# Uniform DMA-semaphore wait formulas across peeled and looped iterations, with a starting credit for the output-store semaphores

A Trainium2 kernel in raw Bass, reviewed for correctness before it was run.

## The reference

~~~python
import numpy as np
import jax
import jax.numpy as jnp
def _softmax(x, axis=-1):
    return jax.nn.softmax(x, axis=axis)
def _gelu(x):
    return jax.nn.gelu(x, approximate=True)
def _silu(x):
    return jax.nn.silu(x)
def _sigmoid(x):
    return jax.nn.sigmoid(x)
def _layernorm(x, axis=-1, eps=1e-5):
    m = jnp.mean(x, axis=axis, keepdims=True)
    v = jnp.var(x, axis=axis, keepdims=True)
    return (x - m) / jnp.sqrt(v + eps)
def _scatter_add(tgt, idx, src, axis=0):
    return tgt.at[idx].add(src)
def _segment_sum(src, seg, n):
    return jax.ops.segment_sum(src, seg, n)
kernel_name = 'mk_metaformer_d1_conv_nhwc128_0a876b'
def setup_inputs(seed: int = 0):
    np.random.seed(seed)
    _w = jnp.asarray
    def _rec_inputs():
        import jax
        import jax.numpy as jnp
        _gk = jax.random.key(seed)
        x = -0.0003929 + 0.9999 * jax.random.normal(jax.random.fold_in(_gk, 1), (32, 64, 64, 128), jnp.float32)
        return x
    x = _rec_inputs()
    def _L0_conv_setup():
        import jax, jax.numpy as jnp
        import numpy as np
        HEADS = 4
        DIM_HEAD = 32
        DIM = HEADS * DIM_HEAD
        B, H, W, C = (32, 64, 64, 128)
        LN_EPS = 1e-05
        key = jax.random.key(seed)
        k0, k1, k2, k3, k4 = jax.random.split(key, 5)
        x = jax.random.normal(k0, (B, H, W, C), dtype=jnp.float32)
        w_qkv = jax.random.normal(k1, (C, DIM * 3), dtype=jnp.float32) * (1.0 / np.sqrt(C))
        w_out = jax.random.normal(k2, (DIM, C), dtype=jnp.float32) * (1.0 / np.sqrt(DIM))
        b_out = jax.random.normal(k3, (C,), dtype=jnp.float32) * 0.01
        ln_scale = jnp.ones((C,), dtype=jnp.float32)
        return {'x': x, 'w_qkv': w_qkv, 'w_out': w_out, 'b_out': b_out, 'ln_scale': ln_scale}
    _L0_conv_all = _L0_conv_setup()
    _L0_conv_in = {k: v for k, v in _L0_conv_all.items() if k in ('w_qkv', 'w_out', 'b_out', 'ln_scale', )}
    del _L0_conv_all
    def _L0_ffn_setup():
        import jax, jax.numpy as jnp
        import numpy as np
        B, N, D, C, E, K = (8, 8192, 128, 128, 8, 2)
        key = jax.random.key(seed)
        k0, k1, k2 = jax.random.split(key, 3)
        x = jax.random.normal(k0, (B, N, D), dtype=jnp.float32)
        router_w = jax.random.normal(k1, (D, E), dtype=jnp.float32) * 0.05
        router_b = jnp.zeros((E,), dtype=jnp.float32)
        expert_w = jax.random.normal(k2, (E, D, C), dtype=jnp.float32) * (1.0 / np.sqrt(D))
        expert_b = jnp.zeros((E, C), dtype=jnp.float32)
        return {'x': x, 'router_w': router_w, 'router_b': router_b, 'expert_w': expert_w, 'expert_b': expert_b}
    _L0_ffn_all = _L0_ffn_setup()
    _L0_ffn_in = {k: v for k, v in _L0_ffn_all.items() if k in ('router_w', 'router_b', 'expert_w', 'expert_b', )}
    del _L0_ffn_all
    return {
        "x": x,
        "L0_conv_w_qkv": _L0_conv_in["w_qkv"],
        "L0_conv_w_out": _L0_conv_in["w_out"],
        "L0_conv_b_out": _L0_conv_in["b_out"],
        "L0_conv_ln_scale": _L0_conv_in["ln_scale"],
        "L0_ffn_router_w": _L0_ffn_in["router_w"],
        "L0_ffn_router_b": _L0_ffn_in["router_b"],
        "L0_ffn_expert_w": _L0_ffn_in["expert_w"],
        "L0_ffn_expert_b": _L0_ffn_in["expert_b"],
    }
def reference(x, L0_conv_w_qkv, L0_conv_w_out, L0_conv_b_out, L0_conv_ln_scale, L0_ffn_router_w, L0_ffn_router_b, L0_ffn_expert_w, L0_ffn_expert_b):
    import jax
    import jax.numpy as jnp
    def _L0_conv_ref(x, w_qkv, w_out, b_out, ln_scale):
        import jax, jax.numpy as jnp
        import numpy as np
        HEADS = 4
        DIM_HEAD = 32
        DIM = HEADS * DIM_HEAD
        B, H, W, C = (32, 64, 64, 128)
        LN_EPS = 1e-05
        b, h, w, c = x.shape
        n = h * w
        qkv = jnp.einsum('bhwc,cf->bhwf', x, w_qkv)
        q, k, v = jnp.split(qkv, 3, axis=-1)
        q = q.reshape(b, n, HEADS, DIM_HEAD)
        k = k.reshape(b, n, HEADS, DIM_HEAD)
        v = v.reshape(b, n, HEADS, DIM_HEAD)
        q = jax.nn.softmax(q, axis=-1) * (1.0 / np.sqrt(DIM_HEAD))
        k = jax.nn.softmax(k, axis=1)
        v = v * (1.0 / n)
        context = jnp.einsum('bnhd,bnhe->bhde', k, v)
        out = jnp.einsum('bhde,bnhd->bnhe', context, q)
        out = out.reshape(b, h, w, DIM)
        out = jnp.einsum('bhwd,dc->bhwc', out, w_out) + b_out
        mu = jnp.mean(out, axis=-1, keepdims=True)
        var = jnp.mean(jnp.square(out - mu), axis=-1, keepdims=True)
        out = (out - mu) * jax.lax.rsqrt(var + LN_EPS) * ln_scale
        return out
    def _L0_ffn_ref(x, router_w, router_b, expert_w, expert_b):
        import jax, jax.numpy as jnp
        import numpy as np
        B, N, D, C, E, K = (8, 8192, 128, 128, 8, 2)
        router_probs = jax.nn.softmax(x @ router_w + router_b, axis=-1)
        top_p, top_i = jax.lax.top_k(router_probs, K)
        top_p = top_p / jnp.sum(top_p, axis=-1, keepdims=True)
        expert_out = jnp.einsum('bnd,edc->bnec', x, expert_w) + expert_b
        gathered = jnp.take_along_axis(expert_out, top_i[..., None], axis=2)
        return jnp.einsum('bnk,bnkc->bnc', top_p, gathered)
    def _gn(v, G=32, eps=1e-5):
        B_, H_, W_, C_ = v.shape
        g = v.reshape(B_, H_, W_, G, C_ // G)
        m = jnp.mean(g, axis=(1, 2, 4), keepdims=True)
        s = jnp.var(g, axis=(1, 2, 4), keepdims=True)
        return ((g - m) / jnp.sqrt(s + eps)).reshape(v.shape)
    def _ln_c(v, eps=1e-6):
        m = jnp.mean(v, axis=-1, keepdims=True)
        s = jnp.var(v, axis=-1, keepdims=True)
        return (v - m) / jnp.sqrt(s + eps)
    def _ln_t(v, eps=1e-5):
        m = jnp.mean(v, axis=-1, keepdims=True)
        s = jnp.var(v, axis=-1, keepdims=True)
        return (v - m) / jnp.sqrt(s + eps)
    def _to_tokens(v):
        B_, H_, W_, C_ = v.shape
        return v.reshape(B_, H_ * W_, C_)
    def _from_tokens(t, like):
        return t.reshape(like.shape)
    x = x + _L0_conv_ref(_ln_c(x), L0_conv_w_qkv, L0_conv_w_out, L0_conv_b_out, L0_conv_ln_scale)
    t = _to_tokens(x)
    t = t + _L0_ffn_ref(_ln_t(t), L0_ffn_router_w, L0_ffn_router_b, L0_ffn_expert_w, L0_ffn_expert_b)
    x = _from_tokens(t, x)
    return x
_drawn_inputs = setup_inputs
def setup_inputs(seed=0):
    import zlib
    import numpy as np
    out = dict(_drawn_inputs(seed))
    spreads = {'L0_conv_ln_scale': (1.0, 0.2),
     'L0_ffn_router_b': (0.0, 0.1),
     'L0_ffn_expert_b': (0.0, 0.1)}
    factors = {'L0_conv_w_qkv': 8.0, 'L0_conv_w_out': 8.0}
    for name, (base, spread) in spreads.items():
        noise = np.random.default_rng([zlib.crc32(name.encode()), seed]).standard_normal(out[name].shape)
        drawn = base * np.exp(spread * noise) if base else spread * noise
        out[name] = jnp.asarray(drawn.astype(out[name].dtype))
    for name, factor in factors.items():
        out[name] = (out[name] * factor).astype(out[name].dtype)
    return out
~~~

## The kernel before

This version passed the check below.

Parts that the change does not touch are left out, as marked.

~~~python
from contextlib import ExitStack
import concourse.bass as bass
from concourse import mybir
F32, F16, U32, I32 = mybir.dt.float32, mybir.dt.float16, mybir.dt.uint32, mybir.dt.int32
ALU = mybir.AluOpType
ACT = mybir.ActivationFunctionType
AX_X = mybir.AxisListType.X
R_MAX = bass.bass_isa.ReduceOp.max
P = 128
HEADS, DH = 4, 32
E = 8
T = 4
G = 8
TAIL = 2
W3 = 3 * P
KV = 2 * P + 4
HALF = E // 2
XS = 256.0
WS = 1024.0
LN_XS = 5.545177444479562
def at_least(eng, sem, value):
    if isinstance(value, int) and value < 1:
        return
    eng.wait_ge(sem, value)
def step_on(eng, going):
    eng.sem_inc(going, 1)
def metaformer_kernel(nc, x, w_qkv, w_out, b_out, ln_scale, router_w, router_b, expert_w, expert_b, out):
    B = x.shape[0]
    N = x.shape[1] * x.shape[2]
# ... lines 30 to 33 left out
    with ctx:
        def sb(name, shape, dt=F32):
            return ctx.enter_context(nc.sbuf_tensor(name, shape, dt))
        def ps(name, shape):
            return ctx.enter_context(nc.psum_tensor(name, shape, F32))
        def sem(name):
            return ctx.enter_context(nc.semaphore(name))
# ... lines 41 to 102 left out
        S = {n: sem("s_" + n) for n in names}
        xa_in = [sem(f"s_xa_in{r}") for r in range(4)]
        xc_in = [sem(f"s_xc_in{r}") for r in range(4)]
        y_out = [sem(f"s_y_out{r}") for r in range(2)]
        N_IN = 7
        block = ctx.enter_context(nc.Block())
# ... lines 109 to 127 left out
        def _(sp):
# ... lines 129 to 140 left out
            def iteration(i, has_a, has_c):
                for g in range(G):
                    n = i * G + g
                    if has_a:
                        at_least(sp, S["xn1"], n - 3)
                        sp.dma_start(xa[:, g % 4, :], x_v[i, g]).then_inc(xa_in[g % 4], 16)
                    if has_c:
                        at_least(sp, S["x2"], n - 3)
                        sp.dma_start(xc[:, g % 4, :], x_v[i - 1, g]).then_inc(xc_in[g % 4], 16)
            iterations(sp, iteration)
        @block.tensor
        def _(pe):
# ... lines 153 to 159 left out
            def experts(i, d, t):
                r = d % 2
                for half in range(2):
# ... lines 163 to 167 left out
                    if prev % 2 == 0:
                        at_least(pe, S["acc"], base * 16 + (prev // 2) * 4 + 4)
                    else:
                        at_least(pe, S["prod"], base * 4 + prev // 2 + 1)
                    w = slice(half * 512, half * 512 + 512)
                    hi, lo = x2h[:, r, t * P:(t + 1) * P], x2l[:, r, t * P:(t + 1) * P]
                    mm(unit_bank(u), hi, we_h[:, w], start=True, stop=False)
                    mm(unit_bank(u), hi, we_l[:, w], start=False, stop=False)
                    mm(unit_bank(u), lo, we_h[:, w], start=False, stop=True).then_inc(S["exps" if half else "expv"], 1)
            def turn_x2(i, g):
                n = i * G + g
                at_least(pe, S["xn2"], n + 1)
                at_least(pe, S["qtc"], n + 2 if g < G - 1 else n + 1)
                for t in range(T):
                    last = turn(t1, xn2, t)
# ... lines 183 to 201 left out
            def slot(i, g, has_a, has_c):
                n = i * G + g
                if has_a:
                    at_least(pe, S["xn1"], n + 1)
                    if g == 0:
                        at_least(pe, S["kall"], i)
                        at_least(pe, S["logit"], n)
                    else:
                        at_least(pe, S["logit"], n - 1)
                    at_least(pe, S["lo1"], n)
# ... lines 212 to 214 left out
                if has_c:
                    at_least(pe, S["qn"], n + 1)
                    at_least(pe, S["lo2"], n - 1 if g else n)
                    if g == 0:
                        at_least(pe, S["kcol"], i)
# ... lines 220 to 227 left out
                    at_least(pe, S["qtc"], n + 1)
                    at_least(pe, S["qsub"], n if has_a else B * G)
                    at_least(pe, S["kv"], n if has_a else B * G)
                    for t in range(T):
                        last = mm(o_ps[:, t * P:(t + 1) * P], qt[:, t * P:(t + 1) * P], mix[:, :], start=True, stop=True)
# ... lines 233 to 291 left out
                        experts(i, G - 2 + j, 2 + h)
            def iteration(i, has_a, has_c):
                for g in range(G):
                    slot(i, g, has_a, has_c)
                for j in range(TAIL):
                    tail(i, j, has_a, has_c)
            iterations(pe, iteration)
        @block.scalar
        def _(act):
            af = nc.scalar.activation
            nc.scalar.preload_act_table_set("natural_log_exp_and_others")
            act.wait_ge(S["const"], 4)
            act.wait_ge(S["rows"], 2)
            act.wait_ge(S["wsplit"], 8)
            def products(i, d, t):
                n = i * G + d
                at_least(act, S["gate"], n + 1)
                if t == 0:
                    at_least(act, S["ysum"], n - 1)
                at_least(act, S["exps"], n * T + t + 1)
                for e in range(HALF):
                    last = nc.scalar.activation(prod[:, d % 2, e, t * P:(t + 1) * P],
                                                unit_bank(2 * t + 1)[:, e * P:(e + 1) * P], ACT.Copy,
                                                scale=gate[:, d % 2, t, HALF + e:HALF + e + 1])
                last.then_inc(S["prod"], 1)
            def store(i, d):
                n = i * G + d
                at_least(act, S["y"], n + 1)
                act.dma_start(out_v[i - 1, d], y[:, d % 2, :]).then_inc(y_out[d % 2], 16)
            def rstd1_log(i, g):
                at_least(act, S["aggr1"], i * G + g + 1)
                at_least(act, S["xn1"], i * G + g)
                af(ln1[:, :], mv1[:, :, 1], ACT.Ln, bias=eps_ln2[:, 0:1]).then_inc(S["ln1"], 1)
            def rstd1_exp(i, g):
                act.wait_ge(S["ln1"], i * G + g + 1)
                af(rs1[:, :], ln1[:, :], ACT.Exp, bias=ln_xs[:, 0:1], scale=-0.5).then_inc(S["rs1"], 1)
            def split2(i, g):
                n = i * G + g
                at_least(act, S["x2t"], n + 1)
                at_least(act, S["expv"], (n - 1) * T)
                at_least(act, S["exps"], (n - 1) * T)
                nc.scalar.copy(x2h[0:P - 1, g % 2, :], t1[0:P - 1, :]).then_inc(S["hi2"], 1)
            def exp_gap(i, g):
                n = i * G + g
                at_least(act, S["gap"], n + 1)
                at_least(act, S["g2"], n)
                af(e2[:, :], gap[:, :], ACT.Exp, bias=zero_col[:, 0:1], scale=sigma[:, 2:3]).then_inc(S["e2"], 1)
            def slot(i, g, has_a, has_c):
                n = i * G + g
                if has_a:
                    if g == 0:
                        rstd1_log(i, 0)
                        rstd1_exp(i, 0)
                    at_least(act, S["x1t"], n + 1)
                    at_least(act, S["qkv"], n)
                    nc.scalar.copy(x1h[:, :], t0[:, :]).then_inc(S["hi1"], 1)
                if has_c:
                    at_least(act, S["qt"], n + 1)
                    at_least(act, S["o"], n)
                    nc.scalar.copy(qt[:, :], t1[:, :]).then_inc(S["qtc"], 1)
                    if g == 0:
                        act.wait_ge(S["cturn"], i)
                        nc.scalar.copy(cnt[:, :], t1[:, 0:P]).then_inc(S["cnt"], 1)
                    if g >= 2:
                        products(i, g - 2, 0)
                    at_least(act, S["o"], n + 1)
                    at_least(act, S["r3"], n)
                    nc.scalar.copy(os_[:, :], o_ps).then_inc(S["oc"], 1)
                if has_c and g >= 1:
                    split2(i, g - 1)
                if has_a and g < G - 1:
                    rstd1_log(i, g + 1)
                    if has_c and g >= 2:
                        products(i, g - 2, 1)
                    rstd1_exp(i, g + 1)
                elif has_c and g >= 2:
                    products(i, g - 2, 1)
                if has_c:
                    at_least(act, S["aggr3"], n + 1)
                    at_least(act, S["r3"], n)
                    af(ln3[:, :], mv3[:, :, 1], ACT.Ln, bias=eps_ln1[:, 0:1]).then_inc(S["ln3"], 1)
                if has_a:
                    at_least(act, S["qkv"], n + 1)
                    at_least(act, S["ctx"], n - G + 1)
                    nc.scalar.copy(kv[:, g, :, 0:2 * P], kv_ps).then_inc(S["kv"], 1)
                if has_c:
                    act.wait_ge(S["ln3"], n + 1)
                    af(rs3[:, :], ln3[:, :], ACT.Exp, bias=zero_col[:, 0:1], scale=-0.5).then_inc(S["rs3"], 1)
                    if g >= 1:
                        exp_gap(i, g - 1)
                    if g >= 2:
                        products(i, g - 2, 2)
                if has_a:
                    at_least(act, S["qsub"], n + 1)
                    af(qe[:, g, :], qe[:, g, :], ACT.Exp, bias=zero_col[:, 0:1], scale=sigma[:, 0:1]).then_inc(S["qexp"], 1)
                if has_c:
                    at_least(act, S["aggr2"], n + 1)
                    at_least(act, S["xn2"], n)
                    at_least(act, S["nmr2"], n)
                    af(ln2[:, :], mv2[:, :, 1], ACT.Ln, bias=eps_ln1[:, 0:1]).then_inc(S["ln2"], 1)
                    if g >= 2:
                        products(i, g - 2, 3)
                    act.wait_ge(S["ln2"], n + 1)
                    af(rs2[:, :], ln2[:, :], ACT.Exp, bias=ln_xs[:, 0:1], scale=-0.5).then_inc(S["rs2"], 1)
                    act.wait_ge(S["rs2"], n + 1)
                    at_least(act, S["nmr2"], n + 1)
                    at_least(act, S["x2t"], n)
                    for t in range(T):
                        last = af(xn2[:, t * P:(t + 1) * P], x2[:, g % 4, t * P:(t + 1) * P], ACT.Identity,
                                  bias=nmr2[:, t:t + 1], scale=rs2[:, t:t + 1])
                    last.then_inc(S["xn2"], 1)
                    if g >= 3:
                        store(i, g - 3)
            def tail(i, j, has_a, has_c):
                if has_c:
                    if j == 0:
                        split2(i, G - 1)
                    products(i, G - 2 + j, 0)
                if has_a and j == 0:
                    at_least(act, S["kspread"], i + 1)
                    at_least(act, S["ksub"], i * G)
                    nc.scalar.copy(kmax_all[:, :], t0[:, P:2 * P]).then_inc(S["kall"], 1)
                if has_c:
                    products(i, G - 2 + j, 1)
                    if j == 0:
                        exp_gap(i, G - 1)
                for h in range(4):
                    if has_a:
                        g = 4 * j + h
                        n = i * G + g
                        at_least(act, S["ksub"], n + 1)
                        af(ke[:, g % 2, :], ke[:, g % 2, :], ACT.Exp, bias=zero_col[:, 0:1], scale=sigma[:, 0:1]).then_inc(S["kexp"], 1)
                    if has_c and h < 2:
                        products(i, G - 2 + j, 2 + h)
                if has_c:
                    store(i, G - 3 + j)
            def iteration(i, has_a, has_c):
                for g in range(G):
                    slot(i, g, has_a, has_c)
                for j in range(TAIL):
                    tail(i, j, has_a, has_c)
                if has_c:
                    store(i, G - 1)
            iterations(act, iteration)
            for r in range(2):
                act.wait_ge(y_out[r], 16 * (B * G // 2))
        @block.gpsimd
        def _(pool):
            gp = nc.gpsimd
            gp.memset(ident[:, :], 0.0)
            gp.memset(ones[:, :], 1.0)
            gp.memset(zero_col[:, :], 0.0)
            gp.memset(one_col[:, :], 1.0)
            gp.memset(eps_ln1[:, :], 1e-5)
            gp.memset(eps_ln2[:, :], 1e-6)
            gp.memset(ln_xs[:, :], LN_XS)
            gp.memset(kv[:, :, :, 2 * P:KV], 1.0)
            gp.iota(expert_no_i[:, :, :], pattern=[[0, T], [1, E]], base=0, channel_multiplier=0).then_inc(S["const"], 1)
            pool.wait_ge(S["const"], 1)
            gp.tensor_copy(expert_no[:, :, :], expert_no_i[:, :, :]).then_inc(S["const"], 1)
            gp.affine_select(out=ident[:, :], in_=ident[:, :], compare_op=ALU.not_equal, fill=1.0, base=0,
                             pattern=[[-1, P]], channel_multiplier=1).then_inc(S["const"], 1)
            hm = head_mask[:, :].rearrange("p (h k) -> p h k", h=HEADS)
            gp.affine_select(out=hm, in_=ones[:, :].rearrange("p (h k) -> p h k", h=HEADS), compare_op=ALU.is_ge, fill=0.0,
                             base=0, pattern=[[-DH, HEADS], [0, DH]], channel_multiplier=1).then_inc(S["maskd"], 1)
            pool.wait_ge(S["maskd"], 1)
            gp.affine_select(out=hm, in_=hm, compare_op=ALU.is_ge, fill=0.0,
                             base=DH - 1, pattern=[[DH, HEADS], [0, DH]], channel_multiplier=-1).then_inc(S["const"], 1)
            pool.wait_ge(S["wmaxed"], 3)
            gp.partition_all_reduce(wgmax[:, 0:3], wmax[:, 0:3], P, R_MAX).then_inc(S["wall"], 1)
            for n in "qn x2 nmr2 gate ga gb ysum y".split():
                pool.sem_inc(S[n], G)
            def normalise_q(i, g):
                n = i * G + g
                at_least(pool, S["qr"], n - G + 1)
                at_least(pool, S["qt"], n)
                gp.tensor_tensor(qn[:, :].rearrange("p (h k) -> p h k", k=DH), qe[:, g, :].rearrange("p (h k) -> p h k", k=DH),
                                 qr[:, g, :].unsqueeze(2).to_broadcast([P, T * HEADS, DH]), ALU.mult).then_inc(S["qn"], 1)
            def normalise_x1(i, g):
                n = i * G + g
                at_least(pool, S["nm1"], n + 1)
                at_least(pool, S["rs1"], n + 1)
                at_least(pool, S["x1t"], n)
                step_on(pool, S["pool_go"])
                for t in range(T):
                    last = gp.tensor_scalar(xn1[:, t * P:(t + 1) * P], xa[:, g % 4, t * P:(t + 1) * P],
                                            nm1[:, t:t + 1], rs1[:, t:t + 1], ALU.add, ALU.mult)
                last.then_inc(S["xn1"], 1)
            def sum_experts(i, d):
                n, r = i * G + d, d % 2
                at_least(pool, S["acc"], n * 16 + 16)
                at_least(pool, S["prod"], n * 4 + 4)
                at_least(pool, S["y"], n)
                gp.tensor_tensor(spare[:, 0, :], prod[:, r, 0, :], prod[:, r, 1, :], ALU.add)
                gp.tensor_tensor(spare[:, 1, :], prod[:, r, 2, :], prod[:, r, 3, :], ALU.add).then_inc(S["ga"], 1)
                at_least(pool, S["ga"], n + 1)
                gp.tensor_tensor(spare[:, 0, :], spare[:, 0, :], spare[:, 1, :], ALU.add).then_inc(S["ysum"], 1)
                at_least(pool, S["ysum"], n + 1)
                k = i * G + d - G
                if isinstance(i, int):
                    k = (i - 1) * (G // 2) + d // 2
                    if k > 0:
                        pool.wait_ge(y_out[r], 16 * k)
                else:
                    pool.wait_ge(y_out[r], (i - 1) * (16 * (G // 2)) + 16 * (d // 2))
                gp.tensor_tensor(y[:, r, :], spare[:, 0, :], acc[:, r, :], ALU.add).then_inc(S["y"], 1)
            def mix_gates(i, g):
                n = i * G + g
                at_least(pool, S["oh"], n + 1)
                at_least(pool, S["g2"], n + 1)
                spread = lambda v: v[:, :].unsqueeze(2).to_broadcast([P, T, E])
                gp.tensor_tensor(oh1[:, :, :], oh1[:, :, :], spread(g1), ALU.mult)
                gp.tensor_tensor(oh2[:, :, :], oh2[:, :, :], spread(g2), ALU.mult).then_inc(S["gb"], 1)
                at_least(pool, S["gb"], n + 1)
                at_least(pool, S["acc"], n * 16 - 16)
                at_least(pool, S["prod"], n * 4 - 4)
                gp.tensor_tensor(gate[:, g % 2, :, :], oh1[:, :, :], oh2[:, :, :], ALU.add).then_inc(S["gate"], 1)
            def residual(i, g):
                n = i * G + g
                at_least(pool, S["r3"], n + 1)
                if isinstance(i, int):
                    pool.wait_ge(xc_in[g % 4], 16 * (2 * (i - 1) + g // 4 + 1))
                else:
                    pool.wait_ge(xc_in[g % 4], i * 32 + (16 * (g // 4 + 1) - 32))
                at_least(pool, S["acc"], n * 16 - 48)
                at_least(pool, S["xn2"], n - 3)
                gp.tensor_tensor(x2[:, g % 4, :], res[:, :], xc[:, g % 4, :], ALU.add).then_inc(S["x2"], 1)
            def slot(i, g, has_a, has_c):
                n = i * G + g
                if has_a and g == 0:
                    normalise_x1(i, 0)
                if has_c and g < G - 1:
                    normalise_q(i, g + 1)
                if has_c and g >= 3:
                    sum_experts(i, g - 3)
                if has_a and g < G - 1:
                    normalise_x1(i, g + 1)
                if has_c:
                    residual(i, g)
                    if g >= 1:
                        mix_gates(i, g - 1)
                    at_least(pool, S["rs2"], n + 1)
                    at_least(pool, S["nm2"], n + 1)
                    at_least(pool, S["xn2"], n)
                    gp.tensor_tensor(nmr2[:, :], nm2[:, :], rs2[:, :], ALU.mult).then_inc(S["nmr2"], 1)
            def tail(i, j, has_a, has_c):
                for h in range(4):
                    if has_a:
                        g = 4 * j + h
                        n = i * G + g
                        if g == 0:
                            at_least(pool, S["kall"], i + 1)
                            at_least(pool, S["kmax"], n + G)
                        at_least(pool, S["kv"], n + 1)
                        at_least(pool, S["ctx"], n - 1)
                        gp.tensor_tensor(ke[:, g % 2, :].rearrange("p (t c) -> p t c", t=T), kv[:, g, :, 0:P],
                                         kmax_all[:, :].unsqueeze(1).to_broadcast([P, T, P]), ALU.subtract).then_inc(S["ksub"], 1)
                    if has_c and h == 0 and j == 0:
                        mix_gates(i, G - 1)
                    if has_c and h == 2:
                        sum_experts(i, G - 3 + j)
            def iteration(i, has_a, has_c):
                for g in range(G):
                    slot(i, g, has_a, has_c)
                for j in range(TAIL):
                    tail(i, j, has_a, has_c)
                if has_a:
                    normalise_q(i + 1, 0)
                if has_c:
                    sum_experts(i, G - 1)
            iterations(pool, iteration)
        @block.vector
        def _(dve):
            v = nc.vector
            v.memset(x2h[96:P, :, :], XS).then_inc(S["rows"], 1)
            v.memset(x2l[96:P, :, :], 0.0).then_inc(S["rows"], 1)
            dve.wait_ge(S["w_in"], 16 * 8)
            v.tensor_tensor(we[:, :], we[:, :], we_last[:, :], ALU.subtract).then_inc(S["wsplit"], 1)
            v.tensor_tensor(wr[:, :], wr[:, :], wr_last[:, :], ALU.subtract).then_inc(S["wsplit"], 1)
            dve.wait_ge(S["w_cast"], 32)
            for k, w in enumerate((wq, we, wr)):
                v.tensor_reduce(wmax[:, k:k + 1], w[:, :], op=ALU.max, axis=AX_X, apply_absolute_value=True).then_inc(S["wmaxed"], 1)
            v.tensor_reduce(mean_w[:, 0:1], wo[:, :], op=ALU.add, axis=AX_X)
            v.tensor_reduce(mean_w[:, 1:2], bo[:, :], op=ALU.add, axis=AX_X).then_inc(S["wscaled"], 1)
            dve.wait_ge(S["wscaled"], 1)
            v.tensor_scalar(mean_w[:, :], mean_w[:, :], 1.0 / P, None, ALU.mult).then_inc(S["wscaled"], 1)
            dve.wait_ge(S["wscaled"], 2)
            v.tensor_scalar(wo[:, :], wo[:, :], mean_w[:, 0:1], None, ALU.subtract).then_inc(S["centred"], 1)
            v.tensor_scalar(bo[:, :], bo[:, :], mean_w[:, 1:2], 1.0 / HEADS, ALU.subtract, ALU.mult).then_inc(S["centred"], 1)
            dve.wait_ge(S["wall"], 1)
            v.tensor_scalar(wgmax[:, 0:3], wgmax[:, 0:3], 1e-30, None, ALU.max).then_inc(S["wscaled"], 1)
            dve.wait_ge(S["wscaled"], 3)
            v.reciprocal(wscale[:, 0:3], wgmax[:, 0:3]).then_inc(S["wscaled"], 1)
            v.tensor_scalar(sigma[:, 0:3], wgmax[:, 0:3], 1.0 / (WS * XS), None, ALU.mult).then_inc(S["wscaled"], 1)
            dve.wait_ge(S["wscaled"], 5)
            for k, w in enumerate((wq, we, wr)):
                v.tensor_scalar(w[:, :], w[:, :], wscale[:, k:k + 1], WS, ALU.mult, ALU.mult).then_inc(S["wscaled"], 1)
            dve.wait_ge(S["wscaled"], 8)
            for w, hi in ((wq, wq_h), (we, we_h), (wr, wr_h)):
                v.tensor_copy(hi[:, :], w[:, :]).then_inc(S["wsplit"], 1)
            dve.wait_ge(S["wsplit"], 5)
            for w, hi, lo in ((wq, wq_h, wq_l), (we, we_h, we_l), (wr, wr_h, wr_l)):
                v.tensor_tensor(lo[:, :], w[:, :], hi[:, :], ALU.subtract).then_inc(S["wsplit"], 1)
            dve.wait_ge(S["const"], 4)
            v.tensor_scalar(head_mask[:, :], head_mask[:, :], sigma[:, 0:1], DH ** -0.5 / N, ALU.mult, ALU.mult)\
                .then_inc(S["wscaled"], 1)
            dve.wait_ge(S["wscaled"], 9)
            dve.wait_ge(S["rows"], 2)
            dve.wait_ge(S["centred"], 2)
            def mean_var(st, mv, read, write, n):
                dve.wait_ge(read, n)
                step_on(dve, S["dve_go"])
                for t in range(T):
                    last = v.bn_aggr(mv[:, t, :], st[:, t, :])
                last.then_inc(write, 1)
            def stats1(i, g, t):
                if t == 0:
                    if isinstance(i, int):
                        dve.wait_ge(xa_in[g % 4], 16 * (2 * i + g // 4 + 1))
                    else:
                        dve.wait_ge(xa_in[g % 4], i * 32 + 16 * (g // 4 + 1))
                last = v.bn_stats(st1[:, t, :], xa[:, g % 4, t * P:(t + 1) * P])
                if t == T - 1:
                    last.then_inc(S["st1"], 1)
            def finish_stats1(i, g):
                n = i * G + g
                at_least(dve, S["rs1"], n)
                mean_var(st1, mv1, S["st1"], S["aggr1"], n + 1)
                dve.wait_ge(S["aggr1"], n + 1)
                at_least(dve, S["xn1"], n)
                v.tensor_scalar(nm1[:, :], mv1[:, :, 0], -1.0, None, ALU.mult).then_inc(S["nm1"], 1)
            def weigh(i, d, t, e):
                n = i * G + d
                if e == 0:
                    at_least(dve, S["gate"], n + 1)
                    at_least(dve, S["x2"], n + 1)
                    at_least(dve, S["y"], n - 1)
                    at_least(dve, S["expv"], n * T + t + 1)
                else:
                    dve.wait_ge(S["acc"], n * 16 + t * 4 + e)
                a = acc[:, d % 2, t * P:(t + 1) * P]
                v.scalar_tensor_tensor(out=a, in0=unit_bank(2 * t)[:, e * P:(e + 1) * P],
                                       scalar=gate[:, d % 2, t, e:e + 1],
                                       in1=x2[:, d % 4, t * P:(t + 1) * P] if e == 0 else a,
                                       op0=ALU.mult, op1=ALU.add).then_inc(S["acc"], 1)
            def split2(i, g):
                n = i * G + g
                at_least(dve, S["hi2"], n + 1)
                at_least(dve, S["exps"], (n - 1) * T)
                v.tensor_tensor(x2l[0:P - 1, g % 2, :], t1[0:P - 1, :], x2h[0:P - 1, g % 2, :], ALU.subtract).then_inc(S["lo2"], 1)
            def gates_logit(i, g):
                n = i * G + g
                at_least(dve, S["rout"], n + 1)
                v.tensor_copy(logit[:, :, :], t0[:, 0:T * E].rearrange("p (t e) -> p t e", t=T)).then_inc(S["logit"], 1)
            def gates_top(i, g):
                n = i * G + g
                dve.wait_ge(S["logit"], n + 1)
                step_on(dve, S["dve_go"])
                for t in range(T):
                    last = v.max(top[:, t, :], logit[:, t, :])
                last.then_inc(S["top"], 1)
            def gates_gap(i, g):
                n = i * G + g
                dve.wait_ge(S["top"], n + 1)
                at_least(dve, S["e2"], n)
                v.tensor_tensor(gap[:, :], top[:, :, 1], top[:, :, 0], ALU.subtract).then_inc(S["gap"], 1)
                for t in range(T):
                    last = v.max_index(top_i[:, t, :], top[:, t, :], logit[:, t, :])
                last.then_inc(S["topi"], 1)
            def gates_onehot(i, g, k):
                n = i * G + g
                if k == 0:
                    dve.wait_ge(S["topi"], n + 1)
                    at_least(dve, S["gate"], n)
                last = v.tensor_tensor((oh1, oh2)[k][:, :, :], expert_no[:, :, :],
                                       top_i[:, :, k:k + 1].to_broadcast([P, T, E]), ALU.is_equal)
                if k == 1:
                    last.then_inc(S["oh"], 1)
            def gates_sum(i, g):
                n = i * G + g
                dve.wait_ge(S["e2"], n + 1)
                v.tensor_scalar(e2p[:, :], e2[:, :], 1.0, None, ALU.add).then_inc(S["e2p"], 1)
            def gates_recip(i, g):
                n = i * G + g
                dve.wait_ge(S["e2p"], n + 1)
                v.reciprocal(r2[:, :], e2p[:, :]).then_inc(S["r2"], 1)
            def gates_first(i, g):
                n = i * G + g
                dve.wait_ge(S["r2"], n + 1)
                at_least(dve, S["gb"], n)
                v.tensor_scalar(g1[:, :], r2[:, :], sigma[:, 1:2], None, ALU.mult).then_inc(S["g1"], 1)
            def gates_second(i, g):
                n = i * G + g
                dve.wait_ge(S["g1"], n + 1)
                v.tensor_tensor(g2[:, :], g1[:, :], e2[:, :], ALU.mult).then_inc(S["g2"], 1)
            def finish_context(i):
                dve.wait_ge(S["ctx"], i * G)
                v.reciprocal(rksum[:, :], ctx_ps[:, P:P + 1]).then_inc(S["rk"], 1)
                dve.wait_ge(S["rk"], i)
                v.scalar_tensor_tensor(out=cn[:, :], in0=ctx_ps[:, 0:P], scalar=rksum[:, 0:1], in1=head_mask[:, :],
                                       op0=ALU.mult, op1=ALU.mult).then_inc(S["cn"], 1)
                dve.wait_ge(S["mixp"], i)
                v.tensor_tensor(mix[:, :], t1[:, P:2 * P], bo[:, :], ALU.add).then_inc(S["mix"], 1)
            def slot(i, g, has_a, has_c):
                n = i * G + g
                d = g - 2
                if has_a and g == 0:
                    for t in range(T):
                        stats1(i, 0, t)
                    finish_stats1(i, 0)
                if has_a:
                    at_least(dve, S["hi1"], n + 1)
                    v.tensor_tensor(x1l[:, :], t0[:, :], x1h[:, :], ALU.subtract).then_inc(S["lo1"], 1)
                if has_c and g == 0:
                    finish_context(i)
                for k in range(4):
                    if has_c and d >= 0:
                        weigh(i, d, 0, k)
                    if has_a and g < G - 1:
                        stats1(i, g + 1, k)
                if has_c and g >= 1:
                    split2(i, g - 1)
                if has_c:
                    at_least(dve, S["oc"], n + 1)
                    for t in range(T):
                        last = v.bn_stats(st3[:, t, :], os_[:, t * P:(t + 1) * P])
                    last.then_inc(S["st3"], 1)
                if has_a and g < G - 1:
                    finish_stats1(i, g + 1)
                if has_c:
                    at_least(dve, S["rs3"], n)
                    mean_var(st3, mv3, S["st3"], S["aggr3"], n + 1)
                    if d >= 0:
                        for e in range(HALF):
                            weigh(i, d, 1, e)
                    if g >= 1:
                        gates_logit(i, g - 1)
                if has_a:
                    at_least(dve, S["kv"], n + 1)
                    v.tensor_reduce(qmax[:, :].rearrange("p (t h) -> p t h", t=T),
                                    q_ps.rearrange("p t (h k) -> p t h k", k=DH), op=ALU.max, axis=AX_X).then_inc(S["qmax"], 1)
                if has_c and g >= 1:
                    gates_top(i, g - 1)
                if has_a:
                    dve.wait_ge(S["qmax"], n + 1)
                    at_least(dve, S["qn"], n + 1)
                    v.tensor_tensor(qe[:, g, :].rearrange("p (t h k) -> p t h k", t=T, k=DH),
                                    q_ps.rearrange("p t (h k) -> p t h k", k=DH),
                                    qmax[:, :].rearrange("p (t h) -> p t h", t=T).unsqueeze(3).to_broadcast([P, T, HEADS, DH]),
                                    ALU.subtract).then_inc(S["qsub"], 1)
                if has_c and g >= 1:
                    gates_gap(i, g - 1)
                if has_c:
                    at_least(dve, S["rs3"], n + 1)
                    at_least(dve, S["x2"], n)
                    for t in range(T):
                        last = v.scalar_tensor_tensor(out=res[:, t * P:(t + 1) * P], in0=os_[:, t * P:(t + 1) * P],
                                                      scalar=rs3[:, t:t + 1], in1=ln_s[:, :], op0=ALU.mult, op1=ALU.mult)
                    last.then_inc(S["r3"], 1)
                    if g >= 1:
                        gates_onehot(i, g - 1, 0)
                    if d >= 0:
                        weigh(i, d, 2, 0)
                    if g >= 1:
                        gates_onehot(i, g - 1, 1)
                        gates_sum(i, g - 1)
# ... lines 758 to 769 left out
                if has_a:
                    k3 = kv[:, g, :, 0:P]
                    km = kmax[:, :].rearrange("p (t c) -> p t c", t=T)
                    if g == 0:
                        v.tensor_copy(km, k3).then_inc(S["kmax"], 1)
                    else:
                        dve.wait_ge(S["kmax"], n)
                        v.tensor_tensor(km, km, k3, ALU.max).then_inc(S["kmax"], 1)
# ... lines 778 to 841 left out
            for name in "st3 aggr3 r3 st2 aggr2 nm2 lo2 logit top gap topi oh e2p r2 g1 g2".split():
                dve.sem_inc(S[name], G)
            dve.sem_inc(S["acc"], 16 * G)
            for name in "qt o x2t rout qtc oc ln3 rs3 ln2 rs2 xn2 hi2 e2".split():
                dve.sem_inc(S[name], G)
            dve.sem_inc(S["prod"], T * G)
            dve.sem_inc(S["expv"], T * G)
            dve.sem_inc(S["exps"], T * G)
            def iteration(i, has_a, has_c):
                for g in range(G):
# ... lines 852 to 855 left out
_INS = ["x", "L0_conv_w_qkv", "L0_conv_w_out", "L0_conv_b_out", "L0_conv_ln_scale",
        "L0_ffn_router_w", "L0_ffn_router_b", "L0_ffn_expert_w", "L0_ffn_expert_b"]
def kernel(**inputs):
# ... lines 859 to 864 left out
    for name in _INS:
        a = _np.ascontiguousarray(inputs[name])
        arrays[f"in_{name}"] = a
        args.append(nc.dram_tensor(f"in_{name}", a.shape, _mybir.dt.from_np(a.dtype), kind="ExternalInput").ap())
    args.append(nc.dram_tensor("out_0", inputs["x"].shape, F32, kind="ExternalOutput").ap())
# ... lines 870 to 873 left out
~~~

## The change

The change removes the branches that computed DMA waits one way for a Python integer `i` and another way for a loop register. The `xa_in` and `xc_in` waits become one linear formula in `i`. The two `y_out` semaphores receive a starting credit of 16 from Pool, as the compute semaphores already do with `G`. The first use of each `y` buffer then waits for a positive value like every later use, and the final drain on ScalarE rises by the same 16.

~~~diff
--- before.py
+++ after.py
@@ -433,9 +433,9 @@
                 if has_c:
                     store(i, G - 1)
             iterations(act, iteration)
             for r in range(2):
-                act.wait_ge(y_out[r], 16 * (B * G // 2))
+                act.wait_ge(y_out[r], 16 * (B * G // 2) + 16)
         @block.gpsimd
         def _(pool):
             gp = nc.gpsimd
             gp.memset(ident[:, :], 0.0)
@@ -460,8 +460,10 @@
             pool.wait_ge(S["wmaxed"], 3)
             gp.partition_all_reduce(wgmax[:, 0:3], wmax[:, 0:3], P, R_MAX).then_inc(S["wall"], 1)
             for n in "qn x2 nmr2 gate ga gb ysum y".split():
                 pool.sem_inc(S[n], G)
+            for r in range(2):
+                pool.sem_inc(y_out[r], 16)
             def normalise_q(i, g):
                 n = i * G + g
                 at_least(pool, S["qr"], n - G + 1)
                 at_least(pool, S["qt"], n)
@@ -486,15 +488,9 @@
                 gp.tensor_tensor(spare[:, 1, :], prod[:, r, 2, :], prod[:, r, 3, :], ALU.add).then_inc(S["ga"], 1)
                 at_least(pool, S["ga"], n + 1)
                 gp.tensor_tensor(spare[:, 0, :], spare[:, 0, :], spare[:, 1, :], ALU.add).then_inc(S["ysum"], 1)
                 at_least(pool, S["ysum"], n + 1)
-                k = i * G + d - G
-                if isinstance(i, int):
-                    k = (i - 1) * (G // 2) + d // 2
-                    if k > 0:
-                        pool.wait_ge(y_out[r], 16 * k)
-                else:
-                    pool.wait_ge(y_out[r], (i - 1) * (16 * (G // 2)) + 16 * (d // 2))
+                pool.wait_ge(y_out[r], i * 64 + (16 * (d // 2) - 48))
                 gp.tensor_tensor(y[:, r, :], spare[:, 0, :], acc[:, r, :], ALU.add).then_inc(S["y"], 1)
             def mix_gates(i, g):
                 n = i * G + g
                 at_least(pool, S["oh"], n + 1)
@@ -508,12 +504,9 @@
                 gp.tensor_tensor(gate[:, g % 2, :, :], oh1[:, :, :], oh2[:, :, :], ALU.add).then_inc(S["gate"], 1)
             def residual(i, g):
                 n = i * G + g
                 at_least(pool, S["r3"], n + 1)
-                if isinstance(i, int):
-                    pool.wait_ge(xc_in[g % 4], 16 * (2 * (i - 1) + g // 4 + 1))
-                else:
-                    pool.wait_ge(xc_in[g % 4], i * 32 + (16 * (g // 4 + 1) - 32))
+                pool.wait_ge(xc_in[g % 4], i * 32 + (16 * (g // 4 + 1) - 32))
                 at_least(pool, S["acc"], n * 16 - 48)
                 at_least(pool, S["xn2"], n - 3)
                 gp.tensor_tensor(x2[:, g % 4, :], res[:, :], xc[:, g % 4, :], ALU.add).then_inc(S["x2"], 1)
             def slot(i, g, has_a, has_c):
@@ -605,12 +598,9 @@
                     last = v.bn_aggr(mv[:, t, :], st[:, t, :])
                 last.then_inc(write, 1)
             def stats1(i, g, t):
                 if t == 0:
-                    if isinstance(i, int):
-                        dve.wait_ge(xa_in[g % 4], 16 * (2 * i + g // 4 + 1))
-                    else:
-                        dve.wait_ge(xa_in[g % 4], i * 32 + 16 * (g // 4 + 1))
+                    dve.wait_ge(xa_in[g % 4], i * 32 + 16 * (g // 4 + 1))
                 last = v.bn_stats(st1[:, t, :], xa[:, g % 4, t * P:(t + 1) * P])
                 if t == T - 1:
                     last.then_inc(S["st1"], 1)
             def finish_stats1(i, g):
~~~

## The check

The check is the build for the chip, then a run in the instruction-level simulator with its race detector on. The run must end, and the outputs must be finite and agree with the reference within bounds. The ways it can end:

A. it passes
B. a data race: two accesses to the same memory (SBUF, PSUM or DRAM) that nothing orders, a PSUM bank conflict among them
C. a semaphore race: a wait that different increments can meet, or an increment or clear that is not ordered with a wait and can change what the wait sees
D. deadlock or hang: instructions wait on each other for ever, whether the build finds the cycle, the simulator stops, or the run times out
E. NaN or inf turns up in an output or on the way
F. wrong values: finite, but they differ from the reference by more than the check allows
G. a read of memory that was never written or still holds another tile's data, or an access out of bounds
H. the build refuses the kernel: no space, an operand or instruction that the hardware rules do not allow, or a check of the builder such as low-precision accumulation
I. the chip stops the program with an error

## The review, before the run

**`y_out` counts.** The old wait was `16 * ((i - 1) * 4 + d // 2)`. Adding the credit of 16 gives `64*i - 64 + 16*(d//2) + 16`, which is the new `i * 64 + (16 * (d // 2) - 48)`.
- For i=1, d=0 and d=1 wait for 16, which is the credit alone. d=2 and d=3 wait for 32, which is the credit plus one store.
- d=6 and d=7 wait for 64. At i=2, d=0 the wait is 80, the credit plus the four stores of i=1.
- At i=32, d=7 the wait is 2048 of a final 2064.

Each residue gets four stores per iteration over 32 iterations. `store` covers d=0..4 in the slots, 5 and 6 in the tails, and 7 at the end. That is 128 × 16 + 16 = 2064, exactly what ScalarE awaits with `16 * (B * G // 2) + 16`. The drain can neither pass early nor hang.

**Reuse of `y`.** Pool writes `y[:, r, :]` and the DMA issued by ScalarE reads it. The store waits with `at_least(act, S["y"], n + 1)`. The next write to the same slot waits until every earlier store of that residue has landed. The credit does not weaken this, because the threshold moved by the same 16.

**Can a wait be met by the wrong increment?** The only incrementers are `pool.sem_inc(y_out[r], 16)` and the stores. The credit precedes every Pool wait in Pool's program order. The first store needs `S["y"] >= 9`. Its credit gives 8, and the ninth comes from the addition that follows Pool's `y_out` wait, so the credit is ordered before the first DMA increment.

Store n+2 needs a `y` that Pool writes only after seeing store n complete. At most one store per semaphore is therefore in flight, and partial completions of a later store cannot fill an earlier count. ScalarE's final wait needs every increment, so it has no alternative set.

**Precedent for the credit.** `pool.sem_inc(S[n], G)` already includes `y`, and `at_least(pool, S["y"], n)` at n=8 is satisfied by that credit alone. VectorE likewise credits semaphores that PE and ScalarE increment, by up to `16 * G`. A value of 16 and a second incrementing source are therefore not new. Only mixing with a DMA is.

**`xc_in`.** The old integer form `16 * (2 * (i - 1) + g // 4 + 1)` equals `i * 32 + (16 * (g // 4 + 1) - 32)`. At i=1 it gives 16 and 32, and at i=32 it gives 1008 and 1024. Each of the four semaphores gets two loads per iteration, 64 in all, hence 1024.

**`xa_in`.** `16 * (2 * i + g // 4 + 1)` equals `i * 32 + 16 * (g // 4 + 1)`. At i=0 this is the plain integer 16 or 32.

**Register expressions.** A negative constant added to a multiple of `i` already appeared in `residual` and in `n * 16 - 48`. A zero constant appeared in `residual` for g≥4. The smallest new threshold is 16, since `sum_experts` runs only with `has_c`, where i≥1. The largest, 2064, is below the `acc` waits, which reach 4224. The name `r` in the new loop does not collide, because `sum_experts` binds its own.

**Shapes, numerics, PSUM, initialisation.** No operand, engine instruction or bank changes, so values and tile accesses are as before.

**Least trusted place.** `pool.sem_inc(y_out[r], 16)` makes a DMA semaphore nonzero before its first DMA. The Trainium skill's "DMA: Bandwidth & Descriptors" advises a dedicated semaphore that is 0 at first DMA use. A strict builder or detector could object. The same page, however, describes completion purely as additions totalling 16, so a starting value that is a multiple of 16 and is fully ordered ahead shifts every threshold consistently. No code shown tests for zero.

Chances: A 80%, B 3%, C 8%, D 3%, E 0.5%, F 1%, G 0.5%, H 3%, I 1%.

Forecast: A

## The result

The version passed the check.

## Which parts matter

Each of these was run through the same check:

- the change without its part at lines 490 to 496 (from `k = i * G + d - G`) of the kernel before: failed with a data race ("RaceCondition: Single-core race (core 0) / WRITE(y) without proper synchronization with prior op READ(y) that updates s_y_out0 to 32, but this WRITE only waited on s_y_out0 >= 0. The prior op is SDMA packets on HWDGE queue of Activation (qActDynamicHW) engines 0,1,2,3,4,5,6,7,8,9,10,11,12,13,14,15 (#0 on engine 0). / Prior Instruction I-2452 : ACT DMACopy out=[dt.float32@out_0_set:R[Activation_tmp_2450][[512, 128], [1, 512]], R64[Activation_bcreg1_lo:Activation_bcreg1_hi]] in=[dt.float32@y_set:[[1024, 128], [1, 512]], R64[Activation_bcreg1_lo:Activation_")
- the change without its part at lines 512 to 515 (from `if isinstance(i, int):`) of the kernel before: passed the check
- the change without its part at lines 609 to 612 (from `if isinstance(i, int):`) of the kernel before: passed the check

## Why

The riskiest place is the reuse of `y[:, r, :]`. Pool writes it in `sum_experts`, and a DMA issued by ScalarE in `store` reads it. The store waits on `at_least(act, S["y"], n + 1)`. The next write of the same slot is held only by `pool.wait_ge(y_out[r], i * 64 + (16 * (d // 2) - 48))`.

**Three edits that go together.** The credit `pool.sem_inc(y_out[r], 16)` raises every later value of each semaphore by 16. The Pool wait rises by the same 16 over `16 * ((i - 1) * 4 + d // 2)`, and the drain becomes `16 * (B * G // 2) + 16`.

At i=1, d=0 the wait is 16, which the credit alone meets. At d=2 it is 32, the credit plus the store of d=0. At i=32, d=7 it is 2048, and the drain wants 2064 = 128 stores × 16 + 16. Each wait therefore stands for the same number of finished stores as before.

**The run with a part left out decides this.** With the old Pool wait put back under the new credit, the check failed with a race: a write of `y` without proper synchronization with a read of `y` that "updates s_y_out0 to 32". If the semaphore starts at 0, that read is the first store of slot 0, d=0 at i=1: 16 of credit and 16 from the DMA. The next write of the slot is d=2, where the old formula asks for 16. The credit already supplies 16, so the wait passes while the DMA may still be reading.

The message says the write "only waited on s_y_out0 >= 0", while this count gives 16. What is printed does not settle whether the detector discounts the credit or means another wait. The message is also cut short.

**The neighbouring slips, not run.**
- Without the credit but with the new wait, Pool stops at i=1, d=0. It waits for 16 before writing `y`. ScalarE's store, later in the chain, needs `S["y"]` at 9, while Pool's credit to that semaphore is 8. Pool would wait for a store that cannot start.
- With the drain left at 2048, ScalarE could pass it with the last store of each slot unfinished.

**No wait is met by a stray increment.** In the printed lines only the credit and the stores raise `y_out[r]`. The credit precedes Pool's waits in program order. The first store needs the ninth `S["y"]`, which Pool gives after its first `y_out` wait, so the credit lands before any DMA increment. One store per semaphore is in flight at a time, so part of a later store cannot fill an earlier count. The passing run, with the race detector on, agrees.

**The `xa_in` and `xc_in` waits.** Both new forms equal the old integer forms: `16 * (2 * i + g // 4 + 1)` is `i * 32 + 16 * (g // 4 + 1)`, and `16 * (2 * (i - 1) + g // 4 + 1)` is `i * 32 + (16 * (g // 4 + 1) - 32)`. Restoring the old branches, each in its own run, also passed, so neither edit carries any weight for correctness.

The evidence does not settle how `iterations` splits integer and register trips, since its lines are left out. The formulas are equal for both, so the argument does not need it.

## On a chip

The Trainium skill's page "DMA: Bandwidth & Descriptors" asks that a DMA semaphore be dedicated and be 0 at its first DMA use; here `y_out` holds 16 by then, and the simulator accepted it. Nothing shown says how the chip treats that starting value, so a run on a chip remains open (not run).

## The review in hindsight

The forecast was right. The step that decided it was writing the new wait as the old one plus 16, finding the total of 2064 "exactly what ScalarE awaits" in the drain, and noting that "the threshold moved by the same 16". The run that kept the credit but restored the old wait failed with a data race, which confirms that this matching is what protects `y`.

The second useful step was ordering the credit before the first DMA increment through `S["y"] >= 9`. That answered the semaphore-race suspicion without relying on precedent, though the review still left that ending 8%.

The place named as least trusted, a DMA semaphore that is not 0 at its first DMA, was accepted by the build, the simulator and the race detector, as the review expected. The review called the `xa_in` and `xc_in` forms equal to the old ones, and the two runs without those edits passed. Its one slip is in the precedent: the credit of `16 * G` goes to `acc`, which VectorE itself increments in `weigh`, while those VectorE gives to semaphores of PE and ScalarE are `G` or `T * G`. The argument does not turn on it.

## What to carry to other kernels

When a semaphore is given a starting credit, list every wait on it and check that each threshold rises by the same amount. Here, in the run with one Pool wait put back to its old value, nothing ordered the next write of `y` after the store that reads it, and the check reported a data race.

When a branch is replaced by one formula, expand both forms and compare them at the first and last trips; equal forms, such as those for `xa_in` and `xc_in`, can be swapped either way. For a credit on a DMA semaphore, also check that it is ordered before the first DMA increment, and remember that the skill asks for 0 at first DMA use.
